# A change to a kernel

A Trainium2 kernel in Tile for eight cores. Each change is traced through the code before it is run; then its result is given, and at the end why.

## The inputs

From the reference program:

~~~python
kernel_name = 'mk_decoder_preln_d1_seqx_r2_706232'
~~~

The reference program's inputs, by name, type and shape, before any split over the cores:

~~~text
x: bfloat16 [1, 4096, 512]
ctx_1024: bfloat16 [1, 3202, 512]
L0_attn_qk_w: bfloat16 [512, 1024]
L0_attn_qk_b: bfloat16 [1024]
L0_attn_lepe_w: bfloat16 [3, 512, 512]
L0_attn_lepe_b: bfloat16 [512]
L0_xattn_Wk: bfloat16 [512, 512]
L0_xattn_Wv: bfloat16 [512, 512]
L0_xattn_bv: bfloat16 [512]
L0_xattn_Wq: bfloat16 [512, 512]
L0_xattn_bq: bfloat16 [512]
L0_xattn_Wo: bfloat16 [512, 512]
L0_xattn_bo: bfloat16 [512]
L0_ffn_w1: bfloat16 [2048, 512]
L0_ffn_b1: bfloat16 [2048]
L0_ffn_w2: bfloat16 [512, 2048]
L0_ffn_b2: bfloat16 [512]
~~~

## The kernel

This version passes the check below.

~~~python
import numpy as np
import concourse.bass as bass
import concourse.tile as tile
from concourse import mybir
BF = mybir.dt.bfloat16
I32 = mybir.dt.int32
F32 = mybir.dt.float32
AF = mybir.ActivationFunctionType
OP = mybir.AluOpType
AX = mybir.AxisListType
W8 = ("core_a", "core_b", "hbm")
N, D, H, KC = 4096, 512, 2048, 3202
R = N // 8
KT = 25
def input_shard_spec():
    return {
        "L0_ffn_w1": (W8, None),
        "L0_ffn_w2": (W8, None),
        "L0_xattn_Wk": (None, W8),
        "L0_xattn_Wo": (W8, None),
    }
def _bf(a):
    import ml_dtypes
    return np.ascontiguousarray(a).astype(ml_dtypes.bfloat16)
def _tables():
    j = np.arange(256, dtype=np.float64)
    theta = (1.0 / np.float32(10000.0) ** (j.astype(np.float32) / np.float32(256))).astype(np.float32)
    ang = (np.arange(N, dtype=np.float32)[:, None] * theta[None, :]).astype(np.float64)
    cs = np.stack([np.cos(ang), np.sin(ang)], 0)
    rk = cs.reshape(2, 8, 4, 128, 256).transpose(1, 3, 0, 2, 4)
    rq = cs.reshape(2, 8, 512, 2, 128).transpose(1, 4, 0, 3, 2)
    return _bf(rk.reshape(8, 128, 2048)), _bf(rq.reshape(8, 128, 2048))
def kernel(tc, ins, outs):
    nc = tc.nc
    out = outs[0][:]
    ins = {k: v[:] for k, v in ins.items()}
    x = ins["x"][0]
    ctx = ins["ctx_1024"][0]
    qk_w, qk_b = ins["L0_attn_qk_w"], ins["L0_attn_qk_b"]
    lepe_w, lepe_b = ins["L0_attn_lepe_w"], ins["L0_attn_lepe_b"]
    Wk, Wv, bv = ins["L0_xattn_Wk"], ins["L0_xattn_Wv"], ins["L0_xattn_bv"]
    Wq, bq = ins["L0_xattn_Wq"], ins["L0_xattn_bq"]
    Wo, bo = ins["L0_xattn_Wo"], ins["L0_xattn_bo"]
    w1, b1, w2, b2 = (ins["L0_ffn_" + k] for k in ("w1", "b1", "w2", "b2"))
    rk_np, rq_np = _tables()
    rk_d = nc.inline_tensor(rk_np, name="rope_rows")
    rq_d = nc.inline_tensor(rq_np, name="rope_cols")
    id_d = nc.inline_tensor(_bf(np.eye(128)), name="ident_bf")
    hm = np.ones((8, 2, 1), np.float32)
    hm[0, 0] = 0.0
    hm[7, 1] = 0.0
    hm_d = nc.inline_tensor(hm, name="halo_mask")
    hs = np.zeros((128, 4, 8), np.float32)
    for p in range(128):
        for tl in range(4):
            hs[p, tl, (tl % 2) * 4 + p // 32] = 1.0 / N
    hs_d = nc.inline_tensor(hs.reshape(128, 32), name="head_sel")
    GR = [list(range(8))]
    import contextlib
    with contextlib.ExitStack() as es:
        sb = es.enter_context(tc.sbuf_pool(name="sb", bufs=1))
        wk = es.enter_context(tc.sbuf_pool(name="wk", bufs=2))
        ps = es.enter_context(tc.psum_pool(name="ps", bufs=1))
        def T(shape, dt, name, **kw):
            return sb.tile(shape, dt, name=name, tag=kw.pop("tag", name), **kw)
        def P(shape, dt, tag, bufs):
            return ps.tile(shape, dt, name=tag, tag=tag, bufs=bufs)
        pid = nc.sync.partition_id()
        xt = T([128, 4, D], BF, "xt")
        halo = T([2, D], BF, "halo")
        ident = T([128, 128], BF, "ident")
        nc.scalar.preload_act_table_set("natural_log_exp_and_others")
        kbr = T([1, D], BF, "kbr")
        nc.scalar.dma_start(out=kbr[:], in_=qk_b[512:1024].unsqueeze(0))
        nc.scalar.dma_start(out=ident[:], in_=id_d[:, :])
        for h in range(2):
            nc.sync.dma_start(out=xt[:, 2 * h:2 * h + 2, :],
                              in_=x[bass.ds(pid * R + h * 256, 256), :].rearrange("(t p) d -> p t d", p=128))
        qkw = T([128, 4, 1024], BF, "qkw")
        nc.sync.dma_start(out=qkw[:, :, 512:1024], in_=qk_w[:, 512:1024].rearrange("(c p) n -> p c n", p=128))
        rk = T([128, 2, 4, 256], BF, "rk")
        rq = T([128, 2, 2, 512], BF, "rq")
        nc.sync.dma_start(out=halo[0:1, :], in_=x[bass.ds((pid * R + (N - 1)) % N, 1), :])
        nc.sync.dma_start(out=halo[1:2, :], in_=x[bass.ds((pid * R + R) % N, 1), :])
        nc.sync.dma_start(out=rk[:].rearrange("p a t j -> p (a t j)"), in_=rk_d[bass.ds(pid, 1), :, :].rearrange("o p f -> (o p) f"))
        nc.sync.dma_start(out=qkw[:, :, 0:512], in_=qk_w[:, 0:512].rearrange("(c p) n -> p c n", p=128))
        hmask = T([2, 1], F32, "hmask")
        nc.sync.dma_start(out=hmask[:], in_=hm_d[bass.ds(pid, 1), :, :].rearrange("o p f -> (o p) f"))
        vec = T([28, 128], BF, "vec")
        nc.gpsimd.dma_start(out=vec[0:16, :], in_=b1.rearrange("(t p) -> t p", p=128))
        nc.gpsimd.dma_start(out=vec[16:20, :], in_=bq.rearrange("(t p) -> t p", p=128))
        nc.gpsimd.dma_start(out=vec[20:24, :], in_=bv.rearrange("(t p) -> t p", p=128))
        for e in range(2):
            nc.gpsimd.dma_start(
                out=vec[24 + 2 * e:26 + 2 * e, :],
                in_=qk_b[0:512].rearrange("(t p e) -> e t p", p=128, e=2)[e])
        lw = T([128, 3, 4, D], BF, "lw")
        for i in range(3):
            nc.sync.dma_start(out=lw[:, i], in_=lepe_w[i].rearrange("(c p) n -> p c n", p=128))
        csh = T([100, 4, D], BF, "csh")
        nc.sync.dma_start(out=csh[:], in_=ctx[bass.ds(pid * 400, 400), :].rearrange("(j p) d -> p j d", p=100))
        nc.sync.dma_start(out=rq[:].rearrange("p a t n -> p (a t n)"), in_=rq_d[bass.ds(pid, 1), :, :].rearrange("o p f -> (o p) f"))
        Wq_s = T([128, 4, D], BF, "Wq_s")
        Wv_s = T([128, 4, D], BF, "Wv_s")
        nc.sync.dma_start(out=Wq_s[:], in_=Wq.rearrange("(c p) n -> p c n", p=128))
        Wk_s = T([128, 4, 64], BF, "Wk_s")
        nc.sync.dma_start(out=Wk_s[:], in_=Wk.rearrange("(c p) n -> p c n", p=128))
        Wo_s = T([64, D], BF, "Wo_s")
        nc.sync.dma_start(out=Wo_s[:], in_=Wo[:, :])
        nc.sync.dma_start(out=Wv_s[:], in_=Wv.rearrange("(c p) n -> p c n", p=128))
        hsel = T([128, 4, 8], F32, "hsel")
        nc.sync.dma_start(out=hsel[:].rearrange("p a b -> p (a b)"), in_=hs_d[:, :])
        lbB = T([128, D], BF, "lbB")
        nc.sync.dma_start(out=lbB[:], in_=lepe_b.unsqueeze(0).to_broadcast([128, D]))
        w1_s = T([128, 2, D], BF, "w1_s")
        nc.sync.dma_start(out=w1_s[:], in_=w1.rearrange("(j p) d -> p j d", p=128))
        w2_s = T([64, H], BF, "w2_s")
        nc.sync.dma_start(out=w2_s[:], in_=w2[:, :])
        ctNt = T([2, D], BF, "ctNt")
        nc.sync.dma_start(out=ctNt[:], in_=ctx[3200:3202, :])
        eps = T([128, 1], F32, "eps")
        nc.vector.memset(eps[:], 1e-5)
        mhalf = T([128, 1], F32, "mhalf")
        nc.vector.memset(mhalf[:], -0.5)
        mone = T([128, 1], F32, "mone")
        nc.vector.memset(mone[:], -1.0)
        ones_f = T([128, 1], F32, "ones_f")
        nc.vector.memset(ones_f[:], 1.0)
        ones_b = T([128, 128], BF, "ones_b")
        nc.vector.memset(ones_b[:], 1.0)
        shA = T([128, 258], BF, "shA")
        shL = T([128, 2], F32, "shL")
        shM = T([128, 4, 64], BF, "shM")
        gM = T([128, 4, 512], BF, "gM")
        gA = T([128, 8, 258], BF, "gA")
        gL = T([128, 8, 2], F32, "gL")
        shKV = T([128, 260], BF, "shKV")
        gKV = T([128, 8, 260], BF, "gKV")
        shB = T([128, 4, 400], BF, "shB")
        gB = T([128, 4, 3200], BF, "gB")
        shC = T([128, 4, 256], BF, "shC")
        gC = T([128, 8, 4, 256], BF, "gC")
        shD = T([128, 16, 64], BF, "shD")
        def gather(cc, dst, src, sem, pat):
            inc = cc.remote_dma_broadcast_einops(dst[:], src[:], remote_sem=sem, repeat=pat)
            cc.wait_inc(sem, inc, acquire=[dst[:]])
        def ln_stats(src, np_, nm, pool=False):
            st = wk.tile([np_, 6], F32, name=nm + "st", tag="st", bufs=4)
            nc.vector.bn_stats(out=st[:], in_=src)
            mv = wk.tile([np_, 2], F32, name=nm + "mv", tag="mv", bufs=4)
            nc.vector.bn_aggr(out=mv[:], in_=st[:])
            rs = wk.tile([np_, 1], F32, name=nm + "rs", tag="rs", bufs=4)
            lg = wk.tile([np_, 1], F32, name=nm + "lg", tag="lg", bufs=4)
            if pool:
                nc.gpsimd.tensor_add(out=lg[:], in0=mv[:, 1:2], in1=eps[0:np_, :])
                nc.gpsimd.tensor_tensor(out=rs[:], in0=lg[:], in1=mhalf[0:np_, :], op=OP.pow)
            else:
                nc.scalar.activation(out=lg[:], in_=mv[:, 1:2], func=AF.Ln, bias=eps[0:np_, :])
                nc.scalar.activation(out=rs[:], in_=lg[:], func=AF.Exp, scale=-0.5)
            return mv, rs
        def layer_norm(src, dst, np_, nm, pool=False):
            mv, rs = ln_stats(src, np_, nm, pool)
            nc.vector.tensor_scalar(out=dst, in0=src, scalar1=mv[:, 0:1], scalar2=rs[:, 0:1],
                                    op0=OP.subtract, op1=OP.mult)
        xn = T([128, 4, D], BF, "xn")
        xnT = T([128, 4, 514], BF, "xnT")
        kk = T([128, 4, 2, 256], BF, "kk")
        for t in range(4):
            layer_norm(xt[:, t, :], xn[:, t, :], 128, f"ln1_{t}")
            tp = P([128, 4, 128], BF, "t", 2)
            for c in range(4):
                nc.tensor.transpose(tp[:, c, :], xn[:, t, c * 128:(c + 1) * 128], ident[:])
            nc.scalar.copy(out=xnT[:, :, 1 + t * 128:1 + t * 128 + 128], in_=tp[:])
        for t in range(4):
            pk = P([128, D], F32, "acc", 4)
            nc.tensor.matmul(pk[:], lhsT=ones_b[0:1, :], rhs=kbr[:], start=True, stop=False)
            for c in range(4):
                nc.tensor.matmul(pk[:], lhsT=xnT[:, c, 1 + t * 128:129 + t * 128], rhs=qkw[:, c, 512:1024],
                                 start=False, stop=(c == 3))
            pke = pk[:].rearrange("p (j e) -> p e j", e=2)
            ke = wk.tile([128, 2, 256], BF, name="ke", tag="ke")
            nc.scalar.activation(out=ke[:], in_=pke, func=AF.Exp)
            nc.vector.tensor_scalar(out=ke[:], in0=ke[:], scalar1=1.0, scalar2=None, op0=OP.min)
            nc.vector.scalar_tensor_tensor(out=kk[:, t, :, :], in0=pke, scalar=1.0, in1=ke[:], op0=OP.add, op1=OP.max)
        krp = T([128, 4, 512], BF, "krp")
        for h in range(2):
            ts = slice(2 * h, 2 * h + 2)
            ke_, ko_ = kk[:, ts, 0, :], kk[:, ts, 1, :]
            cs_, sn_ = rk[:, 0, ts, :], rk[:, 1, ts, :]
            a1 = wk.tile([128, 2, 256], BF, name="a1", tag="a1", bufs=1)
            a2 = wk.tile([128, 2, 256], BF, name="a2", tag="a2", bufs=1)
            nc.gpsimd.tensor_mul(out=a2[:], in0=ko_, in1=sn_)
            nc.vector.tensor_mul(out=a1[:], in0=ke_, in1=cs_)
            nc.vector.tensor_sub(out=krp[:, ts, 0:256], in0=a1[:], in1=a2[:])
            a3 = wk.tile([128, 2, 256], BF, name="a3", tag="a3", bufs=1)
            a4 = wk.tile([128, 2, 256], BF, name="a4", tag="a4", bufs=1)
            nc.vector.tensor_mul(out=a3[:], in0=ko_, in1=cs_)
            nc.vector.tensor_mul(out=a4[:], in0=ke_, in1=sn_)
            nc.vector.tensor_add(out=krp[:, ts, 256:512], in0=a3[:], in1=a4[:])
        pkv = P([128, 4, 128], F32, "s", 2)
        for hp in range(4):
            for t in range(4):
                nc.tensor.matmul(pkv[:, hp, :], lhsT=krp[:, t, hp * 128:hp * 128 + 128],
                                 rhs=xn[:, t, hp * 128:hp * 128 + 128], start=(t == 0), stop=(t == 3))
        pkm = P([128, 4], F32, "t", 2)
        for tl in range(4):
            for t in range(4):
                nc.tensor.matmul(pkm[:, tl:tl + 1], lhsT=kk[:, t, tl // 2, (tl % 2) * 128:(tl % 2) * 128 + 128],
                                 rhs=ones_b[:, 0:1], start=(t == 0), stop=(t == 3))
        kvv = shKV[:, 0:256].rearrange("p (a b) -> p a b", a=4)
        nc.vector.tensor_copy(out=kvv[0:64], in_=pkv[0:64, :, 0:64])
        nc.scalar.copy(out=kvv[64:128], in_=pkv[64:128, :, 64:128])
        nc.vector.tensor_copy(out=shKV[:, 256:260], in_=pkm[:])
        hn = T([2, D], BF, "hn")
        mvh, rsh = ln_stats(halo[:], 2, "halo")
        rsm = T([2, 1], F32, "rsm")
        nc.vector.tensor_mul(out=rsm[:], in0=rsh[:], in1=hmask[:])
        nc.vector.tensor_scalar(out=hn[:], in0=halo[:], scalar1=mvh[:, 0:1], scalar2=rsm[:, 0:1],
                                op0=OP.subtract, op1=OP.mult)
        tp = P([128, 4, 2], BF, "t", 2)
        for c in range(4):
            nc.tensor.transpose(tp[:, c, :], hn[:, c * 128:(c + 1) * 128], ident[0:2, 0:2])
        nc.vector.tensor_copy(out=xnT[:, :, 0:1], in_=tp[:, :, 0:1])
        nc.vector.tensor_copy(out=xnT[:, :, 513:514], in_=tp[:, :, 1:2])
        vecT = T([128, 28], F32, "vecT")
        vecTb = T([128, 28], BF, "vecTb")
        tp = P([128, 28], BF, "t", 2)
        nc.tensor.transpose(tp[:], vec[:], ident[0:28, 0:28])
        nc.vector.tensor_copy(out=vecT[:], in_=tp[:])
        nc.vector.tensor_copy(out=vecTb[:], in_=tp[:])
        qb1 = T([128, 4], F32, "qb1")
        nc.vector.tensor_scalar(out=qb1[:], in0=vecT[:, 24:28], scalar1=1.0, scalar2=None, op0=OP.add)
        qT = T([128, 2, 2, R], BF, "qT")
        for e in range(2):
            for tl in range(2):
                pq = P([128, R], F32, "acc", 4)
                for c in range(4):
                    w = qkw[:, c, tl * 256:tl * 256 + 256].rearrange("p (j e) -> p e j", e=2)[:, e, :]
                    nc.tensor.matmul(pq[:], lhsT=w, rhs=xnT[:, c, 1:513], start=(c == 0), stop=(c == 3))
                bi = 2 * e + tl
                qe = wk.tile([128, R], BF, name="qe", tag="ke")
                nc.scalar.activation(out=qe[:], in_=pq[:], func=AF.Exp, bias=vecT[:, 24 + bi:25 + bi])
                nc.vector.tensor_scalar(out=qe[:], in0=qe[:], scalar1=1.0, scalar2=None, op0=OP.min)
                nc.vector.scalar_tensor_tensor(out=qT[:, e, tl, :], in0=pq[:], scalar=qb1[:, bi:bi + 1], in1=qe[:],
                                               op0=OP.add, op1=OP.max)
        qrT = T([128, 4, R], BF, "qrT", tag="csh")
        qa = T([128, 4, R], BF, "qa", tag="krp")
        qb = T([128, 4, R], BF, "qb", tag="kk")
        nc.gpsimd.tensor_mul(out=qa[:, 2:4], in0=qT[:, 1], in1=rq[:, 1])
        nc.vector.tensor_mul(out=qa[:, 0:2], in0=qT[:, 0], in1=rq[:, 0])
        nc.gpsimd.tensor_mul(out=qb[:, 2:4], in0=qT[:, 0], in1=rq[:, 1])
        nc.vector.tensor_mul(out=qb[:, 0:2], in0=qT[:, 1], in1=rq[:, 0])
        nc.vector.tensor_sub(out=qrT[:, 0:2, :], in0=qa[:, 0:2], in1=qa[:, 2:4])
        nc.vector.tensor_add(out=qrT[:, 2:4, :], in0=qb[:, 0:2], in1=qb[:, 2:4])
        kvB = T([128, 4, 128], BF, "kvB")
        nc.gpsimd.memset(kvB[:], 0.0)
        es.enter_context(tc.manual_schedule(engines={mybir.EngineType.PE}))
        pcs = {}
        xl = T([128, 4, D], F32, "xl")
        def conv(t, i0, i1):
            if i0 == 0:
                pcs[t] = P([128, D], F32, "acc", 4)
                nc.gpsimd.tensor_add(out=xl[:, t, :], in0=xt[:, t, :], in1=lbB[:])
            pc = pcs[t]
            for i in range(i0, i1):
                tap, c = divmod(i, 4)
                nc.tensor.matmul(pc[:], lhsT=xnT[:, c, t * 128 + tap:t * 128 + tap + 128], rhs=lw[:, tap, c, :],
                                 start=(i == 0), stop=(i == 11))
            if i1 == 12:
                nc.vector.tensor_tensor(out=xl[:, t, :], in0=pc[:], in1=xl[:, t, :], op=OP.add)
        def csh_tp(c):
            tp = P([128, 4, 100], BF, "t", 2)
            for j in range(4):
                nc.tensor.transpose(tp[:, j, :], csh[:, j, c * 128:c * 128 + 128], ident[0:100, 0:100])
            nc.scalar.copy(out=shB[:, c, :], in_=tp[:].rearrange("p j n -> p (j n)"))
        pM = P([128, 4, 64], F32, "s", 2)
        for c in range(4):
            for e in range(4):
                nc.tensor.matmul(pM[:, c, :], lhsT=Wq_s[:, e, c * 128:c * 128 + 128], rhs=Wk_s[:, e, :],
                                 start=(e == 0), stop=(e == 3))
        nc.scalar.copy(out=shM[:], in_=pM[:])
        csh_tp(0)
        csh_tp(1)
        conv(0, 0, 4)
        csh_tp(2)
        conv(0, 4, 8)
        csh_tp(3)
        conv(0, 8, 12)
        tp = P([128, 4, 64], BF, "t", 2)
        for c in range(4):
            nc.tensor.transpose(tp[:, c, :], Wo_s[:, c * 128:c * 128 + 128], ident[0:64, 0:64])
        WoT = T([128, 4, 64], BF, "WoT")
        nc.scalar.copy(out=WoT[:], in_=tp[:])
        def uprep():
            pU = P([128, 4 * 64 + 2], F32, "s", 2)
            for c in range(4):
                for f in range(4):
                    nc.tensor.matmul(pU[:, c * 64:c * 64 + 64], lhsT=Wv_s[:, f, c * 128:c * 128 + 128], rhs=WoT[:, f, :],
                                     start=(f == 0), stop=(f == 3))
            for i, w in enumerate((Wk_s, WoT)):
                for o in (0, 64):
                    for e in range(4):
                        v = 16 + 4 * i + e
                        nc.tensor.matmul(pU[o:o + 64, 256 + i:257 + i], lhsT=w[:, e, :], rhs=vecTb[:, v:v + 1],
                                         start=(e == 0), stop=(e == 3))
            nc.scalar.copy(out=shA[:], in_=pU[:])
        with tc.collective(replica_groups=GR, shared_outs=[t[:] for t in (gM, gA, gKV, gB)], sems=4) as cc:
            sM, sA, sKV, sB = cc.sems
            gather(cc, gKV, shKV, sKV, "R p f -> S p R f")
            gather(cc, gM, shM, sM, "R p c f -> S p c (R f)")
            gather(cc, gB, shB, sB, "R p c f -> S p c (R f)")
            conv(1, 0, 4)
            uprep()
            gather(cc, gA, shA, sA, "R p f -> S p R f")
            b_trig = cc.last_trigger
        ctN = T([128, KT, D], BF, "ctN")
        boB = T([128, D], BF, "boB", tag="halo")
        b2B = T([128, D], BF, "b2B", tag="hn")
        def late_load(**kw):
            d = nc.sync.dma_start(**kw)
            tc.add_manual_dep(d.ins, b_trig.ins.name,
                              mybir.DependencyInfo(mybir.DependencyClass.Sync, mybir.DependencyReason.DATA),
                              reason="after the sends")
        for q in range(5):
            late_load(out=ctN[:, 5 * q:5 * q + 5, :],
                      in_=ctx[640 * q:640 * q + 640, :].rearrange("(k p) d -> p k d", p=128))
        late_load(out=boB[:], in_=bo.unsqueeze(0).to_broadcast([128, D]))
        late_load(out=b2B[:], in_=b2.unsqueeze(0).to_broadcast([128, D]))
        pkvs = P([128, 260], F32, "s", 2)
        for r in range(8):
            nc.tensor.matmul(pkvs[:], lhsT=ident[:], rhs=gKV[:, r, :], start=(r == 0), stop=(r == 7))
        kvs = pkvs[:, 0:256].rearrange("p (a b) -> p a b", a=4)
        kms = T([128, 4], F32, "kms")
        nc.vector.tensor_copy(out=kms[:], in_=pkvs[:, 256:260])
        nc.scalar.mul(out=kvB[0:64, :, 0:64], in_=kvs[0:64], mul=1.0 / 64)
        nc.scalar.mul(out=kvB[64:128, :, 64:128], in_=kvs[64:128], mul=1.0 / 64)
        conv(1, 4, 8)
        kmB = T([128, 4, 8], BF, "kmB")
        nc.vector.tensor_tensor(out=kmB[:], in0=hsel[:], in1=kms[:].unsqueeze(2).to_broadcast([128, 4, 8]),
                                op=OP.mult)
        pz = P([128, 4, 8], F32, "t", 2)
        for t in range(4):
            for tl in range(4):
                nc.tensor.matmul(pz[:, t, :], lhsT=qT[:, tl // 2, tl % 2, t * 128:t * 128 + 128], rhs=kmB[:, tl, :],
                                 start=(tl == 0), stop=(tl == 3))
        zz = T([128, 4, 8], F32, "zz")
        nc.vector.tensor_scalar(out=zz[:], in0=pz[:], scalar1=1e-6, scalar2=None, op0=OP.add)
        nc.vector.reciprocal(out=zz[:], in_=zz[:])
        x1 = T([128, 4, D], F32, "x1")
        HR = 256
        x1T_ = T([128, 2, 4, HR], BF, "x1T", tag="xn")
        x1T = [x1T_[:, h] for h in range(2)]
        def attn_mm(t):
            pa = P([128, 8, 64], F32, "s", 2)
            paf = pa[:].rearrange("p h e -> p (h e)")
            for hp in range(4):
                nc.tensor.matmul(paf[:, hp * 128:hp * 128 + 128], lhsT=qrT[:, hp, t * 128:t * 128 + 128],
                                 rhs=kvB[:, hp, :], start=True, stop=True)
            return pa
        def attn_ln(t, pa):
            at = wk.tile([128, 8, 64], F32, name="at", tag="at", bufs=2)
            nc.vector.tensor_tensor(out=at[:], in0=pa[:], in1=zz[:, t, :].unsqueeze(2).to_broadcast([128, 8, 64]),
                                    op=OP.mult)
            nc.vector.tensor_add(out=x1[:, t, :], in0=at[:].rearrange("p h e -> p (h e)"), in1=xl[:, t, :])
            xb = wk.tile([128, D], BF, name="xb", tag="xb")
            layer_norm(x1[:, t, :], xb[:], 128, f"ln2_{t}")
            return xb
        def attn_tp(t, xb):
            tp = P([128, 4, 128], BF, "t", 2)
            for c in range(4):
                nc.tensor.transpose(tp[:, c, :], xb[:, c * 128:c * 128 + 128], ident[:])
            nc.scalar.copy(out=x1T[t // 2][:, :, (t % 2) * 128:(t % 2) * 128 + 128], in_=tp[:])
        pas = [attn_mm(0), attn_mm(1)]
        conv(1, 8, 12)
        xbs = [attn_ln(0, pas[0]), attn_ln(1, pas[1])]
        conv(2, 0, 12)
        pas.append(attn_mm(2))
        ctTt = T([128, 4, 2], BF, "ctTt")
        tp = P([128, 4, 2], BF, "t", 2)
        for c in range(4):
            nc.tensor.transpose(tp[:, c, :], ctNt[:, c * 128:c * 128 + 128], ident[0:2, 0:2])
        nc.scalar.copy(out=ctTt[:], in_=tp[:])
        attn_tp(0, xbs[0])
        conv(3, 0, 4)
        attn_tp(1, xbs[1])
        conv(3, 4, 12)
        pas.append(attn_mm(3))
        xbs += [attn_ln(2, pas[2]), attn_ln(3, pas[3])]
        al1 = T([128, 2], F32, "al1")
        def w1_sign():
            nc.vector.tensor_reduce(out=al1[:], in_=w1_s[:], axis=AX.X, op=OP.add, apply_absolute_value=True)
            nc.vector.tensor_scalar(out=shL[:], in0=al1[:], scalar1=1.0 / D, scalar2=None, op0=OP.mult)
            nc.scalar.sign(out=w1_s[:], in_=w1_s[:])
        def w1_tp(c):
            tp = P([128, 2, 128], BF, "t", 2)
            for j in range(2):
                nc.tensor.transpose(tp[:, j, :], w1_s[:, j, c * 128:c * 128 + 128], ident[:])
            nc.vector.tensor_copy(out=shC[:, c, :], in_=tp[:].rearrange("p j n -> p (j n)"))
        al2 = T([64, 1], F32, "al2")
        def w2_scale():
            nc.vector.tensor_reduce(out=al2[:], in_=w2_s[:], axis=AX.X, op=OP.add, apply_absolute_value=True)
            nc.vector.tensor_scalar(out=al2[:], in0=al2[:], scalar1=1.0 / H, scalar2=None, op0=OP.mult)
            nc.scalar.sign(out=w2_s[:], in_=w2_s[:])
            nc.vector.tensor_scalar(out=w2_s[:], in0=w2_s[:], scalar1=al2[:, 0:1], scalar2=None, op0=OP.mult)
        def w2_tp(g):
            tp = P([128, 8, 64], BF, "t", 2)
            for i in range(8):
                ht = 8 * g + i
                nc.tensor.transpose(tp[:, i, :], w2_s[:, ht * 128:ht * 128 + 128], ident[0:64, 0:64])
            nc.vector.tensor_copy(out=shD[:, 8 * g:8 * g + 8, :], in_=tp[:])
        cq = T([128, 4], F32, "cq")
        gA2 = gA[:, :, 256].rearrange("p (t s) -> p s t", s=2)
        for s_ in range(2):
            nc.scalar.copy(out=cq[s_ * 64:s_ * 64 + 64, :], in_=gA2[s_ * 64:s_ * 64 + 64, s_, :])
        gU = gA[:, :, 0:256].rearrange("p r (c n) -> p r c n", c=4)
        bvo = T([128, D], F32, "bvo", tag="w1_s")
        SC = 1.0 / float(np.sqrt(512.0))
        qpT_ = T([128, 2] + [4, HR], BF, "qpT", tag="rk")
        qpT = [qpT_[:, h] for h in range(2)]
        prb = [[T([128, 8, 2, HR], BF, f"pr{h}a", tag=("lw", "qkw")[h]), T([128, 5, 2, HR], BF, f"pr{h}b")] for h in range(2)]
        lsum_ = T([128, 2, 2, HR], F32, "lsum", tag="Wq_s")
        lsum = [lsum_[:, h] for h in range(2)]
        rl = T([128, 4], F32, "rl")
        lok = T([128, 4], BF, "lok")
        co_ = T([128, 2] + [4, HR], BF, "co", tag="Wv_s")
        co = [co_[:, h] for h in range(2)]
        x2 = T([128, 4, D], F32, "x2", tag="xl")
        x2T_ = T([128, 2] + [4, HR], BF, "x2T", tag="xnT")
        x2T = [x2T_[:, h] for h in range(2)]
        def qproj(h):
            for tl in range(4):
                pq = P([128, HR], F32, "s", 2)
                for c in range(4):
                    nc.tensor.matmul(pq[:], lhsT=gM[:, c, tl * 128:tl * 128 + 128], rhs=x1T[h][:, c, :],
                                     start=(c == 0), stop=(c == 3))
                nc.scalar.activation(out=qpT[h][:, tl, :], in_=pq[:], func=AF.Identity, bias=cq[:, tl:tl + 1])
        def pr(h, kp):
            return prb[h][0][:, kp] if kp < 8 else prb[h][1][:, kp - 8]
        def keys(kt):
            return 128 if kt < KT else 2
        def cross(h, inject):
            lag = 3 - h
            pv = [P([128, HR], F32, "acc", 4) for _ in range(4)]
            def pv_mm(kp):
                for kt in (2 * kp, 2 * kp + 1):
                    kn = keys(kt)
                    for dt in range(4):
                        l = ctN[:, kt, dt * 128:dt * 128 + 128] if kt < KT else ctNt[:, dt * 128:dt * 128 + 128]
                        nc.tensor.matmul(pv[dt][:], lhsT=l, rhs=pr(h, kp)[0:kn, kt % 2, :], start=(kt == 0), stop=(kt == KT))
            for kp in range(13):
                sp = P([128, 2, HR], F32, "s", 2)
                for kt in (2 * kp, 2 * kp + 1):
                    kn = keys(kt)
                    for c in range(4):
                        l = gB[:, c, kt * 128:kt * 128 + 128] if kt < KT else ctTt[:, c, :]
                        nc.tensor.matmul(sp[0:kn, kt % 2, :], lhsT=l, rhs=qpT[h][:, c, :], start=(c == 0), stop=(c == 3))
                p = pr(h, kp)
                if kp < 12:
                    nc.scalar.activation(out=p, in_=sp[:], func=AF.Exp, scale=SC)
                    if kp == 0:
                        nc.vector.tensor_copy(out=lsum[h], in_=p)
                    else:
                        nc.vector.tensor_add(out=lsum[h], in0=lsum[h], in1=p)
                else:
                    nc.scalar.activation(out=p[:, 0], in_=sp[:, 0], func=AF.Exp, scale=SC)
                    nc.scalar.activation(out=p[0:2, 1], in_=sp[0:2, 1], func=AF.Exp, scale=SC)
                    nc.vector.tensor_add(out=lsum[h][:, 0], in0=lsum[h][:, 0], in1=p[:, 0])
                    nc.vector.tensor_add(out=lsum[h][0:2, 1], in0=lsum[h][0:2, 1], in1=p[0:2, 1])
                if kp >= lag:
                    pv_mm(kp - lag)
                if kp in inject:
                    inject[kp]()
            for kp in range(13 - lag, 13):
                pv_mm(kp)
            pl = P([128, 2], F32, "t", 2)
            for t in range(2):
                for i in range(2):
                    nc.tensor.matmul(pl[:, t:t + 1], lhsT=lsum[h][:, i, t * 128:t * 128 + 128], rhs=ones_f[:],
                                     start=(i == 0), stop=(i == 1))
            hs_ = slice(2 * h, 2 * h + 2)
            nc.vector.reciprocal(out=rl[:, hs_], in_=pl[:])
            nc.vector.tensor_scalar(out=lok[:, hs_], in0=pl[:], scalar1=1e-16, scalar2=None, op0=OP.is_gt)
            nc.vector.scalar_tensor_tensor(out=lok[:, hs_], in0=pl[:], scalar=1e24, in1=lok[:, hs_],
                                           op0=OP.is_lt, op1=OP.mult)
            for dt in range(4):
                eng = nc.scalar.copy if dt % 2 else nc.vector.tensor_copy
                eng(out=co[h][:, dt, :], in_=pv[dt][:])
        def oproj_mm(t, tag="s", bufs=2):
            h, o = t // 2, (t % 2) * 128
            pu = P([128, 8, 64], F32, tag, bufs)
            for c in range(4):
                nc.tensor.matmul(pu[:], lhsT=co[h][:, c, o:o + 128], rhs=gU[:, :, c, :], start=(c == 0), stop=(c == 3))
            nc.vector.scalar_tensor_tensor(out=x2[:, t, :], in0=pu[:].rearrange("p r n -> p (r n)"), scalar=rl[:, t:t + 1],
                                           in1=x1[:, t, :], op0=OP.mult, op1=OP.add)
            xb = wk.tile([128, D], BF, name="xb", tag="xb")
            layer_norm(x2[:, t, :], xb[:], 128, f"ln3_{t}", pool=True)
            nc.gpsimd.tensor_add(out=x2[:, t, :], in0=x2[:, t, :], in1=b2B[:])
            return xb
        def oproj_tp(t, xb):
            h, o = t // 2, (t % 2) * 128
            tp = P([128, 4, 128], BF, *(("t", 2) if t < 2 else ("acc", 4)))
            for c in range(4):
                nc.tensor.transpose(tp[:, c, :], xb[:, c * 128:c * 128 + 128], ident[:])
            nc.vector.tensor_copy(out=x2T[h][:, :, o:o + 128], in_=tp[:])
        def add_bvo():
            dg = T([64, 8, 64], BF, "dg", tag="Wo_s")
            nc.vector.tensor_tensor(out=dg[:], in0=ident[0:64, 0:64].unsqueeze(1).to_broadcast([64, 8, 64]),
                                    in1=gA[0:64, :, 257:258].to_broadcast([64, 8, 64]), op=OP.mult)
            pbv = P([128, 8, 64], F32, "t", 2)
            nc.tensor.matmul(pbv[:], lhsT=ones_b[0:64, :], rhs=dg[:], start=True, stop=True)
            nc.vector.tensor_tensor(out=bvo[:], in0=pbv[:].rearrange("p r n -> p (r n)"), in1=boB[:], op=OP.add)
            for t in range(4):
                nc.gpsimd.tensor_add(out=x1[:, t, :], in0=x1[:, t, :], in1=bvo[:])
        def send_c():
            with tc.collective(replica_groups=GR, shared_outs=[gC[:], gL[:]], sems=2) as cc:
                gather(cc, gC, shC, cc.sems[0], "R p c f -> S p R c f")
                gather(cc, gL, shL, cc.sems[1], "R p f -> S p R f")
        late = {}
        def later(key, fn):
            late[key] = fn()
        qproj(0)
        def steps(*fns):
            return lambda: [f() for f in fns]
        cross(0, {0: lambda: attn_tp(2, xbs[2]), 1: lambda: attn_tp(3, xbs[3]), 2: w1_sign, 3: lambda: w1_tp(0),
                  4: lambda: w1_tp(1), 5: lambda: w1_tp(2), 6: steps(lambda: w1_tp(3), send_c), 7: w2_scale,
                  8: lambda: w2_tp(0), 9: lambda: w2_tp(1), 10: add_bvo, 11: lambda: qproj(1)})
        cross(1, {1: lambda: later(0, lambda: oproj_mm(0)), 2: lambda: later(1, lambda: oproj_mm(1)),
                  4: lambda: oproj_tp(0, late[0]), 5: lambda: oproj_tp(1, late[1])})
        flag = T([1, 1], I32, "flag")
        flf = T([1, 1], F32, "flf")
        def count_good():
            pfl = P([1, 4], F32, "acc", 4)
            nc.tensor.matmul(pfl[:], lhsT=ones_b[:, 0:1], rhs=lok[:], start=True, stop=True)
            nc.vector.tensor_reduce(out=flf[:], in_=pfl[:], axis=AX.X, op=OP.add)
            nc.vector.tensor_copy(out=flag[:], in_=flf[:])
        gD = T([128, 8, 16, 64], BF, "gD", tag="gB")
        with tc.collective(replica_groups=GR, shared_outs=[gD[:]], sems=1) as cc:
            gather(cc, gD, shD, cc.sems[0], "R p c f -> S p R c f")
        obt = T([128, 4, D], BF, "obt", tag="rq")
        hTt = [T([128, 16, HR], BF, f"hT{h}", tag=("lw", "qkw")[h]) for h in range(2)]
        def ffn1(h, inject):
            for ht in range(16):
                r, j = divmod(ht, 2)
                ph = P([128, HR], F32, "st"[ht % 2], 2)
                for c in range(4):
                    nc.tensor.matmul(ph[:], lhsT=gC[:, r, c, j * 128:j * 128 + 128], rhs=x2T[h][:, c, :],
                                     start=(c == 0), stop=(c == 3))
                nc.scalar.activation(out=hTt[h][:, ht, :], in_=ph[:], func=AF.Gelu,
                                     scale=gL[:, r, j:j + 1], bias=vecT[:, ht:ht + 1])
                if ht in inject:
                    inject[ht]()
        def guarded():
            m_ = T([128, 4], F32, "m_")
            l_ = T([128, 4], F32, "l_")
            ac = T([128, 4, D], F32, "ac", tag="ctN")
            nc.vector.memset(m_[:], -3e38)
            nc.vector.memset(l_[:], 0.0)
            nc.vector.memset(ac[:], 0.0)
            ct2 = T([128, 2, D], BF, "ct2", tag="pr1b")
            ct, ctT = ct2[:, 0], ct2[:, 1].rearrange("p (c k) -> p c k", c=4)
            def block(ctile, ctt, kn):
                for t in range(4):
                    h, o = t // 2, (t % 2) * 128
                    sp = P([128, 128], F32, "s", 2)
                    for c in range(4):
                        nc.tensor.matmul(sp[:, 0:kn], lhsT=qpT[h][:, c, o:o + 128], rhs=ctt[:, c, 0:kn],
                                         start=(c == 0), stop=(c == 3))
                    mx = wk.tile([128, 4], F32, name="mx", tag="mx")
                    nc.vector.tensor_reduce(out=mx[:, 0:1], in_=sp[:, 0:kn], axis=AX.X, op=OP.max)
                    nc.vector.tensor_max(mx[:, 1:2], mx[:, 0:1], m_[:, t:t + 1])
                    nc.vector.tensor_scalar(out=mx[:, 2:3], in0=mx[:, 1:2], scalar1=-SC, scalar2=None, op0=OP.mult)
                    nc.scalar.activation(out=mx[:, 3:4], in_=m_[:, t:t + 1], func=AF.Exp, scale=SC, bias=mx[:, 2:3])
                    nc.vector.tensor_copy(out=m_[:, t:t + 1], in_=mx[:, 1:2])
                    pe = wk.tile([128, 128], BF, name="pe", tag="pe")
                    rs = wk.tile([128, 1], F32, name="prs", tag="prs")
                    nc.scalar.activation(out=pe[:, 0:kn], in_=sp[:, 0:kn], func=AF.Exp, scale=SC, bias=mx[:, 2:3],
                                         accum_out=rs[:])
                    nc.vector.scalar_tensor_tensor(out=l_[:, t:t + 1], in0=l_[:, t:t + 1], scalar=mx[:, 3:4],
                                                   in1=rs[:], op0=OP.mult, op1=OP.add)
                    tp = P([128, 128], BF, "t", 2)
                    nc.tensor.transpose(tp[0:kn, :], pe[:, 0:kn], ident[:])
                    pT = wk.tile([128, 128], BF, name="pT", tag="pT")
                    nc.vector.tensor_copy(out=pT[0:kn, :], in_=tp[0:kn, :])
                    pv = P([128, D], F32, "acc", 4)
                    nc.tensor.matmul(pv[:], lhsT=pT[0:kn, :], rhs=ctile[0:kn, :], start=True, stop=True)
                    nc.vector.scalar_tensor_tensor(out=ac[:, t, :], in0=ac[:, t, :], scalar=mx[:, 3:4],
                                                   in1=pv[:], op0=OP.mult, op1=OP.add)
            block(ctNt, ctTt, 2)
            with tc.For_i(0, KT * 128, 128) as i:
                nc.sync.dma_start(out=ct, in_=ctx[bass.ds(i, 128), :])
                tp = P([128, 4, 128], BF, "t", 2)
                for c in range(4):
                    nc.tensor.transpose(tp[:, c, :], ct[:, c * 128:c * 128 + 128], ident[:])
                nc.vector.tensor_copy(out=ctT, in_=tp[:])
                block(ct, ctT, 128)
            nc.vector.reciprocal(out=l_[:], in_=l_[:])
            nc.vector.memset(rl[:], 1.0)
            for t in range(4):
                h, o = t // 2, (t % 2) * 128
                xb = wk.tile([128, D], BF, name="xb", tag="xb")
                nc.vector.tensor_scalar(out=xb[:], in0=ac[:, t, :], scalar1=l_[:, t:t + 1], scalar2=None, op0=OP.mult)
                tp = P([128, 4, 128], BF, "t", 2)
                for c in range(4):
                    nc.tensor.transpose(tp[:, c, :], xb[:, c * 128:c * 128 + 128], ident[:])
                nc.vector.tensor_copy(out=co[h][:, :, o:o + 128], in_=tp[:])
            for t in range(4):
                oproj_tp(t, oproj_mm(t))
            ffn1(0, {})
        ffn1(0, {3: lambda: later(2, lambda: oproj_mm(2, "acc", 4)), 4: lambda: later(3, lambda: oproj_mm(3, "acc", 4)),
                 5: count_good, 12: lambda: oproj_tp(2, late[2]), 14: lambda: oproj_tp(3, late[3])})
        good = nc.values_load(flag[0:1, 0:1], min_val=0, max_val=512,
                              skip_runtime_bounds_check_because="a count of 512 zeros and ones")
        with tc.If(good != 512):
            guarded()
        evA = T([128, 3, 8, D], BF, "evA", tag="ctN")
        evB = T([128, 8, D], BF, "evB", tag="x1")
        ev = [evA[:, 0], evA[:, 1], evA[:, 2], evB[:]]
        with tc.collective(replica_groups=GR, shared_outs=[evA[:], evB[:]], sems=4) as cc:
            for t in range(4):
                h, o = t // 2, (t % 2) * 128
                if t == 2:
                    ffn1(1, {})
                po = P([128, 8, 64], F32, "acc", 4)
                for ht in range(16):
                    nc.tensor.matmul(po[:], lhsT=hTt[h][:, ht, o:o + 128], rhs=gD[:, :, ht, :],
                                     start=(ht == 0), stop=(ht == 15))
                ob = obt[:, t, :]
                nc.vector.tensor_tensor(out=ob, in0=po[:].rearrange("p r n -> p (r n)"), in1=x2[:, t, :], op=OP.add)
                inc = cc.remote_dma_broadcast_einops(ev[t], ob, remote_sem=cc.sems[t], repeat="R p f -> S p R f")
                cc.wait_inc(cc.sems[t], inc, acquire=[ev[t]])
                ov = out[0].rearrange("(r t p) d -> t p r d", r=8, p=128)[t]
                nc.sync.dma_start(out=ov, in_=ev[t])
~~~

## The check

Each version is built for the chip and then run in the instruction-level simulator with its race detector on. The run must end, and the outputs must be finite and agree with the reference within bounds. A version can fail by a data race, a semaphore race, a deadlock, NaN or inf, wrong values, a read of memory that it has not written, or a refusal by the build. The simulator fills memory that was never written with NaN and refuses most reads of bytes that still belong to an earlier tile. Tile gives a tile its slot at its first write; tiles of one tag take their slots in the order in which the code first writes them, while other ready work may be reordered; a deadlock over slots is found when the kernel is built. The race detector takes semaphore waits and drains, with what follows from them, as order. Queue order serves between TensorE's matmuls and transposes, except in the row-tile case below; on another engine it does not order a compute instruction's write after an earlier compute instruction's read, whatever the distance. It also counts as data races, when nothing orders them, two engines on one PSUM bank and 32-partition quadrant, reads included; two matmuls from different row tiles of one tiling mode into one bank and quadrant; and two Pool instructions in which different Q7 cores both read or both write the same 16 partitions, the cores being counted from each operand's start partition. A wait on an engine's compute instruction covers its earlier compute instructions. Most reads of SBUF or PSUM bytes last written under another tensor's name are refused, padding included.

## Change 1, to the kernel above

~~~diff
--- before.py
+++ after.py
@@ -254,7 +254,7 @@
         nc.vector.tensor_add(out=qrT[:, 2:4, :], in0=qb[:, 0:2], in1=qb[:, 2:4])
         kvB = T([128, 4, 128], BF, "kvB")
         nc.gpsimd.memset(kvB[:], 0.0)
-        es.enter_context(tc.manual_schedule(engines={mybir.EngineType.PE}))
+        es.enter_context(tc.manual_schedule(engines={mybir.EngineType.PE, mybir.EngineType.DVE, mybir.EngineType.Activation}))
         pcs = {}
         xl = T([128, 4, D], F32, "xl")
         def conv(t, i0, i1):
@@ -357,24 +357,34 @@
                 nc.tensor.matmul(paf[:, hp * 128:hp * 128 + 128], lhsT=qrT[:, hp, t * 128:t * 128 + 128],
                                  rhs=kvB[:, hp, :], start=True, stop=True)
             return pa
-        def attn_ln(t, pa):
-            at = wk.tile([128, 8, 64], F32, name="at", tag="at", bufs=2)
-            nc.vector.tensor_tensor(out=at[:], in0=pa[:], in1=zz[:, t, :].unsqueeze(2).to_broadcast([128, 8, 64]),
-                                    op=OP.mult)
-            nc.vector.tensor_add(out=x1[:, t, :], in0=at[:].rearrange("p h e -> p (h e)"), in1=xl[:, t, :])
-            xb = wk.tile([128, D], BF, name="xb", tag="xb")
-            layer_norm(x1[:, t, :], xb[:], 128, f"ln2_{t}")
-            return xb
+        def attn_mul(t):
+            nc.vector.tensor_tensor(out=x1[:, t, :].rearrange("p (h e) -> p h e", h=8), in0=pas[t][:],
+                                    in1=zz[:, t, :].unsqueeze(2).to_broadcast([128, 8, 64]), op=OP.mult)
+        def attn_ln(ts):
+            rsv, xbv = {}, []
+            for t in ts:
+                nc.vector.tensor_add(out=x1[:, t, :], in0=x1[:, t, :], in1=xl[:, t, :])
+                rsv[t] = ln_stats(x1[:, t, :], 128, f"ln2_{t}")
+            for t in ts:
+                mv, rs = rsv[t]
+                xb = wk.tile([128, D], BF, name="xb", tag="xb")
+                nc.vector.tensor_scalar(out=xb[:], in0=x1[:, t, :], scalar1=mv[:, 0:1], scalar2=rs[:, 0:1],
+                                        op0=OP.subtract, op1=OP.mult)
+                xbv.append(xb)
+            return xbv
         def attn_tp(t, xb):
             tp = P([128, 4, 128], BF, "t", 2)
             for c in range(4):
                 nc.tensor.transpose(tp[:, c, :], xb[:, c * 128:c * 128 + 128], ident[:])
             nc.scalar.copy(out=x1T[t // 2][:, :, (t % 2) * 128:(t % 2) * 128 + 128], in_=tp[:])
         pas = [attn_mm(0), attn_mm(1)]
+        attn_mul(0)
+        attn_mul(1)
         conv(1, 8, 12)
-        xbs = [attn_ln(0, pas[0]), attn_ln(1, pas[1])]
+        xbs = attn_ln((0, 1))
         conv(2, 0, 12)
         pas.append(attn_mm(2))
+        attn_mul(2)
         ctTt = T([128, 4, 2], BF, "ctTt")
         tp = P([128, 4, 2], BF, "t", 2)
         for c in range(4):
@@ -385,7 +395,7 @@
         attn_tp(1, xbs[1])
         conv(3, 4, 12)
         pas.append(attn_mm(3))
-        xbs += [attn_ln(2, pas[2]), attn_ln(3, pas[3])]
+        attn_mul(3)
         al1 = T([128, 2], F32, "al1")
         def w1_sign():
             nc.vector.tensor_reduce(out=al1[:], in_=w1_s[:], axis=AX.X, op=OP.add, apply_absolute_value=True)
@@ -521,7 +531,7 @@
         qproj(0)
         def steps(*fns):
             return lambda: [f() for f in fns]
-        cross(0, {0: lambda: attn_tp(2, xbs[2]), 1: lambda: attn_tp(3, xbs[3]), 2: w1_sign, 3: lambda: w1_tp(0),
+        cross(0, {0: lambda: xbs.extend(attn_ln((2, 3))), 1: lambda: attn_tp(2, xbs[2]), 2: steps(lambda: attn_tp(3, xbs[3]), w1_sign), 3: lambda: w1_tp(0),
                   4: lambda: w1_tp(1), 5: lambda: w1_tp(2), 6: steps(lambda: w1_tp(3), send_c), 7: w2_scale,
                   8: lambda: w2_tp(0), 9: lambda: w2_tp(1), 10: add_bvo, 11: lambda: qproj(1)})
         cross(1, {1: lambda: later(0, lambda: oproj_mm(0)), 2: lambda: later(1, lambda: oproj_mm(1)),
~~~

### Trace

1. The diff in order.
 - Hunk 1: `manual_schedule(engines={PE, DVE, Activation})` replaces PE alone. From there to the end, vector and scalar instructions keep the written order. All later pool tags are touched.
 - Hunk 2a: `attn_ln(t, pa)` becomes `attn_mul(t)` (PSUM tag "s" to `x1`) and `attn_ln(ts)` (in-place add of `xl`, stats, then `xb`). Tag "at" goes away.
 - Hunk 2b: `attn_mul(0)` and `attn_mul(1)` come before `conv(1, 8, 12)`; `attn_ln((0, 1))` after it; `attn_mul(2)` after `attn_mm(2)`.
 - Hunk 3: `attn_mul(3)` after `attn_mm(3)`.
 - Hunk 4: `attn_ln((2, 3))` moves to kp 0 of `cross(0)`, `attn_tp(2)` to kp 1, and `attn_tp(3)` with `w1_sign` to kp 2.

2. Names and shapes. `attn_mul` uses `pas[t]`. The list is assigned by `pas = [attn_mm(0), attn_mm(1)]` before the first call, then appended before `attn_mul(2)` and `attn_mul(3)`. The output is `x1[:, t, :]` viewed as [128, 8, 64], the tile `pas[t]` is [128, 8, 64] fp32, and `zz[:, t, :]` broadcasts to the same shape. One input is in PSUM and one in SBUF, so the Trainium skill's limit of one PSUM tensor input per VectorE instruction (the PSUM page) holds. `xbs = attn_ln((0, 1))` returns a list, and `xbs.extend` makes indices 2 and 3 at kp 0, before kp 1 reads `xbs[2]` and kp 2 reads `xbs[3]`. The lambdas run at those trips, so no index is out of range.

3. Are the values the same? Formerly `at = pa * zz` in fp32, then `x1 = at + xl`. Now `x1 = pa * zz` in fp32, then `x1 = x1 + xl` over equal addresses. The add is an elementwise fp32 `tensor_tensor`, with output and first input exactly aligned. The Trainium skill warns that a same-engine read after write needs a semaphore, and the mul, add and `bn_stats` chain is such a case. All are tracked accesses to tile `x1`, for which Tile emits the waits; no manual critical section surrounds them. The normalisation is `layer_norm` written out with the same operands.

4. Is `xl` complete? `attn_ln((0, 1))` follows `conv(1, 8, 12)`, whose last line adds `pc` into `xl[:, 1]`; `xl[:, 0]` ended in `conv(0, 8, 12)`. `attn_ln((2, 3))` runs after `conv(2, 0, 12)` and `conv(3, 4, 12)`. Tag "xl" passes to `x2`, first written by `oproj_mm(0)` in `cross(1)`, after the kp 0 read. Both orders hold.

5. Does in-order issue close a cycle over PSUM slots? Tag "s" has two. `pkvs` is read by the `kms` copy and two `scalar.mul` calls. `pa0` takes the other slot and `pa1` waits for `pkvs`, whose readers are written earlier. `attn_mul(0)` and `attn_mul(1)` free both before `pa2`. `attn_mul(2)` frees its slot before `pa3`'s successors, and `attn_mul(3)` precedes `qproj(0)`, whose `pq` tiles rotate with ACT reads written immediately after each. In `cross`, `sp` at kp is read by its Exp before the next `sp`. Every release is written before the first write that needs it.
 Tag "t": `tp` for `attn_tp(2)` at kp 1, for `attn_tp(3)` at kp 2, and `w1_tp(0)` at kp 3 each have a copy written straight after.
 Tag "acc", four slots: `pcs[0]` to `pcs[3]` each end with their add, before `pv` is first written at kp 3. `cross(1)` rewrites `pv` at kp 2, after the `co` copies of `cross(0)`.

6. SBUF work tags. "xb" has two: `xb0` and `xb1` are transposed by `attn_tp(0)` and `attn_tp(1)` before the `xb2` write at kp 0. `xb2` and `xb3` are transposed at kp 1 and kp 2, before `oproj_mm(0)` in `cross(1)`. "st", "mv", "rs" and "lg" have four each, and the split version holds at most two `mv` and two `rs` across the loops. This closes.

7. Single-slot tags: does any new tile's first write stand before the old tile's last read in the written order? One does. `qrT` has `tag="csh"` and is written by `tensor_sub` before the manual region, while `csh` is read inside it by `csh_tp(0..3)`. Suppose DVE cannot pass that `tensor_sub`. Which instructions do the transposes need? PE order is `pM`, `csh_tp(0)`, `csh_tp(1)`, `conv(0, 0, 4)`, `csh_tp(2)`, `conv(0, 4, 8)`, `csh_tp(3)`. `pM` takes the second "s" slot: the only earlier "s" tile is `pkv`, whose `kvv` copies are all written before `qrT`. The `tp` slots need the `vecT` and `vecTb` copies, also earlier, then the ACT copies into `shB`. `conv(0)` needs an "acc" slot freed by the q block's DVE ops, earlier too. The only vector op in that stretch is the add at the end of `conv(0, 8, 12)`, written after `csh_tp(3)`. ACT's `shM` and `shB` copies need nothing from `qrT`. So DVE waits for the transposes and the transposes never wait for DVE behind it; no cycle.
 The others go forward. `x1T` on "xn" is written after the last `xn` read. `prb` on "lw" starts after `conv(3, 4, 12)`, and on "qkw" after the q block. `bvo` on "w1_s" is written at kp 10, after `w1_tp(3)` at kp 6. `co` on "Wv_s" and `dg` on "Wo_s" follow `uprep` and the `WoT` transposes. `hTt` on "lw" follows the end of `cross(0)`, and on "qkw" the end of `cross(1)`.

8. Can in-order ACT or DVE stall a collective? `shKV` is written before the region. `shM` and `shB` copies stand before the collective, and the `pU` copy to `shA` before `gA`'s gather. ACT's first gather-dependent work is the two `scalar.mul` calls, and DVE's is `kms`, both written after the four sends. `cq` needs `gA` later still. `shL` and `shC` come at kp 2 to 6, before `send_c` ends kp 6; `shD` at kp 8 and 9, before the `gD` gather. No source of a send lies behind its own gathered data.

9. Moved consumers. `x1T[1]` is filled at kp 1 and 2 and read by `qproj(1)` at kp 11. `add_bvo` at kp 10 changes `x1` on Pool after LN2 has read it, a tracked dependence. The `flag` load and the `If` and `For_i` bodies stay in written order; `guarded` itself uses "s", "t" and "acc" with the reader after each write.

10. Weighing. SBUF shrinks by the "at" tiles. The riskiest new access is the in-order vector queue behind the `qrT` write that waits for `csh`. It is closed by PE and ACT doing `csh_tp` without any later vector op. What doubt is left lies in how the builder treats a three-engine manual region around the `If`. The forecast is a pass.

Verdict before the run: it passes the check (chance of passing: 86 in 100).

### Result

The version passed the check.

## Why change 1 passed

A near version deadlocked:

~~~text
concourse.bass_interp.DeadlockException: Deadlock detected!
Tile s_700 (needed by I-701, InstMatmult from kernel.py::441) is waiting for a slot of tag 's' (without tag= or offset=, a tile's tag is its name) of pool 'ps' (bufs=2); all of that tag's slots are held by s_639, s_678.
If the tiles on a line above must be live at the same time, raise bufs= for their tag or give some of them another tag.
Core 0, ins I-702, InstMatmult from kernel.py::441 deadlocked waiting for instruction I-701, InstMatmult from kernel.py::441 to start in instruction I-702
[cut]
~~~

From that version to this one:

~~~diff
--- before.py
+++ after.py
@@ -358,12 +358,11 @@
                                  rhs=kvB[:, hp, :], start=True, stop=True)
             return pa
+        def attn_mul(t):
+            nc.vector.tensor_tensor(out=x1[:, t, :].rearrange("p (h e) -> p h e", h=8), in0=pas[t][:],
+                                    in1=zz[:, t, :].unsqueeze(2).to_broadcast([128, 8, 64]), op=OP.mult)
         def attn_ln(ts):
-            ats, rsv, xbv = {}, {}, []
+            rsv, xbv = {}, []
             for t in ts:
-                ats[t] = wk.tile([128, 8, 64], F32, name="at", tag="at", bufs=2)
-                nc.vector.tensor_tensor(out=ats[t][:], in0=pas[t][:],
-                                        in1=zz[:, t, :].unsqueeze(2).to_broadcast([128, 8, 64]), op=OP.mult)
-            for t in ts:
-                nc.vector.tensor_add(out=x1[:, t, :], in0=ats[t][:].rearrange("p h e -> p (h e)"), in1=xl[:, t, :])
+                nc.vector.tensor_add(out=x1[:, t, :], in0=x1[:, t, :], in1=xl[:, t, :])
                 rsv[t] = ln_stats(x1[:, t, :], 128, f"ln2_{t}")
             for t in ts:
@@ -380,8 +379,11 @@
             nc.scalar.copy(out=x1T[t // 2][:, :, (t % 2) * 128:(t % 2) * 128 + 128], in_=tp[:])
         pas = [attn_mm(0), attn_mm(1)]
+        attn_mul(0)
+        attn_mul(1)
         conv(1, 8, 12)
         xbs = attn_ln((0, 1))
         conv(2, 0, 12)
         pas.append(attn_mm(2))
+        attn_mul(2)
         ctTt = T([128, 4, 2], BF, "ctTt")
         tp = P([128, 4, 2], BF, "t", 2)
@@ -394,4 +396,5 @@
         conv(3, 4, 12)
         pas.append(attn_mm(3))
+        attn_mul(3)
         al1 = T([128, 2], F32, "al1")
         def w1_sign():
~~~

The place most likely to break was the two-slot PSUM tag "s". `pa = P([128, 8, 64], F32, "s", 2)` gives `pas[2]` and `pas[3]` both slots, and `qproj(0)` then asks for `pq = P([128, HR], F32, "s", 2)` before `cross(0, …)` is entered. At least one slot must therefore lose its last reader before `qproj(0)` can start; here both do, in the code written before it.

The lines that do this are `attn_mul(2)` after `pas.append(attn_mm(2))` and `attn_mul(3)` after `pas.append(attn_mm(3))`. Each reads `pas[t][:]` into `x1`, after which nothing reads the tile.

The near version kept that multiply inside `attn_ln(ts)`. The diff does not touch the `cross(0, …)` call, so its call for tiles 2 and 3 sat in the kp 0 injection, as in this version, and the reads stood behind `qproj(0)` and the first scores in the written order. The vector engine was in manual order too, and its kp 0 copy into `lsum`, which needs those scores, stood before the multiplies, so the reads could not move ahead. PE, in manual order, then could not start its matmul: the message says `s_700` waits while all slots are held by `s_639, s_678`. Counted from the hunk headers, line 441 of the near version is the matmul in `qproj`. No `pq` can take a slot until `pas[2]` or `pas[3]` has been read, so `s_700` is the first `pq` and the two held tiles are `pas[2]` and `pas[3]`. The rule, from the message and the Tile slot scheme, is that a slot is freed only after its tile's last accessor.

For tiles 0 and 1 the early multiplies free the slots before `attn_mm(2)`.

On a chip. No chip run of this version is shown, and a pass in the simulator leaves that open.

The trace in hindsight. The forecast was right. Step 5 decided it: `attn_mul(2)` and `attn_mul(3)` release the "s" slots before `qproj(0)`.

Step 5 says that `pv` is first written at kp 3 and that `cross(1)` rewrites it at kp 2: recounted, `lag = 3 - h` gives 3 and 2, so both numbers stand. Step 6's four-deep statistics tags also recount correctly. Step 8's "four sends" counts `gKV`, `gM`, `gB` and `gA`, which is right.



The pass settles step 10's doubt about the three-engine manual region around the `If`, as far as build and simulator go. Step 8 rested on `wait_inc` holding no engine without showing it; the settled fact is that by default it executes nothing and later accesses to the acquired buffers wait.

To carry over. When a consumer is moved later past other users of the same PSUM tag under a manual engine order, check that every slot's last read is still written before the first write that needs that slot.
